# A change to a kernel

A Trainium2 kernel in raw Bass. Each change is traced through the code before it is run; then its result is given, and at the end why.

## The inputs

The reference program's inputs, by name, type and shape:

~~~text
x: float32 [6250, 512]
src: int32 [100000]
dst: int32 [100000]
node_vec1: float32 [6250, 1]
L0_gnn_W1: float32 [512, 8]
L0_gnn_b1: float32 [8]
L0_gnn_gamma: float32 [8]
L0_gnn_beta: float32 [8]
L0_gnn_W2: float32 [8, 512]
L0_gnn_b2: float32 [512]
L0_ffn_w_gate: float32 [1408, 512]
L0_ffn_w_up: float32 [1408, 512]
L0_ffn_w_down: float32 [512, 1408]
L1_gnn_alpha: float32 []
L1_gnn_W: float32 [512, 512]
L1_gnn_b: float32 [512]
L1_ffn_switch_w: float32 [16, 512]
L1_ffn_switch_b: float32 [16]
L1_ffn_expert_w: float32 [16, 512, 512]
L1_ffn_expert_b: float32 [16, 512]
~~~

## The kernel

This version passes the check below. Parts that the changes do not touch are left out, as marked.

~~~python
import concourse.bass as bass
from concourse import mybir
from contextlib import ExitStack
F32 = mybir.dt.float32
F32R = mybir.dt.float32r
BF16 = mybir.dt.bfloat16
F16 = mybir.dt.float16
I32 = mybir.dt.int32
I16 = mybir.dt.int16
U32 = mybir.dt.uint32
ALU = mybir.AluOpType
ACT = mybir.ActivationFunctionType
AX = mybir.AxisListType.X
ds = bass.ds
P = 128
# ... lines 16 to 23 left out
EP = 112
C = EB * EP
U = 20
# ... lines 27 to 29 left out
CU = -(-C // U)
CV = C // V
CX = C + U - 1
BY_U = -(-(1 << 16) // U)
assert all(n * BY_U >> 16 == n // U for n in range(C + 2 * U))
Q = 4
CQ = C // Q
# ... lines 37 to 58 left out
    def step(self, ins):
        ins.then_inc(self.sem, 1)
        if self.i is None:
            self.n += 1
            self.eng.wait_ge(self.sem, self.n)
        else:
            self.k += 1
            self.eng.wait_ge(self.sem, self.i * self.per + (self.start + self.k))
def bc(ap, shape):
    return ap.to_broadcast(list(shape))
def wait_alone(eng, sem, value, fence):
    eng.wait_ge(sem, value)
    eng.sem_inc(fence, 1)
def gather_units(nc, pool, table, srcT, msg, landed, msg_ready):
    def arrived(u):
        pool.wait_ge(landed[u % 2], (u // 2 + 1) * V * 16)
        pool.sem_inc(msg_ready, V // VS)
    for u in range(CV):
        for c in range(u * V, (u + 1) * V):
            nc.gpsimd.indirect_dma_start(msg[:, c, :], None, table,
                                         bass.IndirectOffsetOnAxis(ap=srcT[:, c:c + 1], axis=0)).then_inc(landed[u % 2], 16)
        if u > 0:
            arrived(u - 1)
    arrived(CV - 1)
def tile_range(eng, ranges, t, rows):
    top = {0: (0, C - 1), 1: (1, CU + 1), 2: (1, C // VS + U // VS), 3: (0, NT * (CU + 1))}
    return [eng.value_load(ranges[0:1, j, ds(t, 1)], min_val=top[j][0], max_val=top[j][1]) for j in rows]
def chunk_at(nc, first, b, k, size):
    at = nc.s_assert_within(first + b * U + k, 0, CX - size, skip_runtime_bounds_check_because=
                            "first + units * U <= CX, as block A computes the ranges")
    return ds(at, size)
def build_unit(nc, dve, t, ranges, dstT, tiota, onehot, msg, rest, mstage, split, ready, used, msg_ready):
    c0, units, rows, before = tile_range(dve, ranges, t, (0, 1, 2, 3))
    with dve.Fori(0, units) as b:
        dve.wait_ge(msg_ready, rows + b * (U // VS))
        dve.wait_ge(used, before + b + 1)
        at = chunk_at(nc, c0, b, 0, U)
        hi, mid, lo = (mstage[:, :, j * H:(j + 1) * H] for j in range(3))
        nc.vector.tensor_copy(hi, msg[:, at, :]).then_inc(split, 1)
        dve.wait_ge(split, (before + b) * 3 + 1)
        nc.vector.tensor_tensor(rest[:], msg[:, at, :], hi, ALU.subtract).then_inc(split, 1)
        dve.wait_ge(split, (before + b) * 3 + 2)
# ... lines 101 to 107 stand in the diff
    units, before = tile_range(pe, ranges, t, (1, 3))
    nc.tensor.matmul(acc, identb[:], zerob[:, 0:H3], start=True, stop=False)
    with pe.Fori(0, units) as b:
        pe.wait_ge(ready, before + b + 1)
        for k in range(U):
            last = nc.tensor.matmul(acc, onehot[:, k, :], mstage[:, k, :], start=False, stop=False)
        last.then_inc(used, 1)
    return nc.tensor.matmul(acc, identb[:], zerob[:, 0:H3], start=False, stop=True)
def sum_columns(nc, pe, t, ranges, own, mstage, identb, zerob, acc, onehot, ready, used):
    units, before = tile_range(pe, ranges, t, (1, 3))
    for j in range(COLS):
        nc.tensor.matmul(acc[j * HX:(j + 1) * HX, :], own if j == 0 else zerob[:], identb[:], start=True, stop=False)
    with pe.Fori(0, units) as b:
        pe.wait_ge(ready, before + b + 1)
        for k in range(U):
            j = k % COLS
            last = nc.tensor.matmul(acc[j * HX:j * HX + H3, :], mstage[:, k, :], onehot[:, k, :], start=False, stop=False)
        last.then_inc(used, 1)
    for j in range(COLS):
        last = nc.tensor.matmul(acc[j * HX:(j + 1) * HX, :], zerob[:], identb[:], start=False, stop=True)
    return last
GROUPS = ((0, 1, 2, 3), (4, 5, 6))
def groups(loop, part):
    def run(steps, body, g):
        ks = GROUPS[g]
        for step, j in steps:
            if j is None:
                step(body, g)
            elif j < len(ks):
                step(body, ks[j], j)
# ... lines 138 to 192 left out
def program(nc, x, src, dst, node_vec, W1, b1, gamma, beta, W2, b2, w_gate, w_up, w_down,
            alpha, Wg, bg, switch_w, switch_b, expert_w, expert_b, out):
    with ExitStack() as whole:
        def sb(ctx, name, shape, dt):
            return ctx.enter_context(nc.sbuf_tensor(name, shape, dt))
        def pb(ctx, name, shape, dt):
            return ctx.enter_context(nc.psum_tensor(name, shape, dt))
# ... lines 200 to 223 left out
        iota = sb(whole, "iota", [P, P], F32)
# ... lines 225 to 239 left out
        with ExitStack() as ctx:
# ... lines 241 to 273 left out
            pT = [pb(ctx, f"pT{i}", [P, D], F32) for i in range(2)]
            pH = pb(ctx, "pH", [P, 512], F32)
            pD = pb(ctx, "pD", [P, 512], F32)
            pL = [pb(ctx, f"pL{i}", [P, 512], F32) for i in range(2)]
# ... lines 278 to 306 left out
            def _(pool):
# ... lines 308 to 314 left out
                nc.gpsimd.iota(iota[:], [[1, P]], base=0, channel_multiplier=0,
                               allow_small_or_imprecise_dtypes=True)
                nc.gpsimd.iota(cid[:, 0, :], [[1, EB]], base=1, channel_multiplier=EB,
                               allow_small_or_imprecise_dtypes=True)
                nc.gpsimd.iota(cid[:, 1, :], [[-1, EB]], base=1000, channel_multiplier=-EB,
# ... lines 320 to 322 left out
            def _(dve):
# ... lines 324 to 336 left out
                tiles = bc(iota[0:EP, 0:NT].unsqueeze(1), full)
                own.step(nc.vector.tensor_tensor(pres[:, 0], bc(mm[:, 0, :].unsqueeze(2), full), tiles, ALU.is_le))
                own.step(nc.vector.tensor_tensor(pres[:, 1], bc(mm[:, 1, :].unsqueeze(2), full), tiles, ALU.is_ge))
                own.step(nc.vector.tensor_tensor(pres[:, 2], pres[:, 0], pres[:, 1], ALU.mult))
                for j in range(2):
                    own.step(nc.vector.tensor_tensor(pres[:, 0], pres[:, 2], bc(cid[:, j, :].unsqueeze(2), full), ALU.mult))
# ... lines 343 to 361 left out
                own.step(nc.vector.tensor_scalar_min(r[2], r[2], float(C - 1)))
                own.step(nc.vector.tensor_sub(r[3], r[0], r[2]))
                own.step(nc.vector.tensor_scalar(r[3], r[3], 1.0, float(U - 1), ALU.max, ALU.add))
                own.step(nc.vector.tensor_scalar_add(r[4], r[2], float(U + VS - 1)))
                own.step(nc.vector.tensor_scalar_mul(r[3], r[3], float(BY_U)))
# ... lines 367 to 382 left out
                def histogram(i, m):
                    n, h = i * HG + m, m % 2
                    dve.wait_ge(s["hist_used"], n + 1)
                    nc.vector.tensor_tensor(
                        ol[:, h, :, :], bc(iota[:].unsqueeze(1), (P, HU, P)),
                        bc(lo_f[:, ds(n * HU, HU)].unsqueeze(2), (P, HU, P)), ALU.is_equal).then_inc(s["ol"], 1)
                    nc.vector.tensor_tensor(
                        oh[:, h, :, :], bc(iota[:, 0:NT].unsqueeze(1), (P, HU, NT)),
                        bc(hiT_f[:, ds(n * HU, HU)].unsqueeze(2), (P, HU, NT)), ALU.is_equal).then_inc(s["oh"], 1)
# ... lines 392 to 421 left out
                own.step(nc.vector.tensor_tensor(hid[:], h1[:], bc(dinv[:].unsqueeze(2), (P, NT, H)), ALU.mult))
# ... lines 423 to 472 left out
                def layer1(i, k):
                    if k == 0:
                        pe.wait_ge(s["h_used"], i + 1)
                    pe.wait_ge(s["xT"], i * G + (k + 1))
                    for c in range(DK):
                        last = nc.tensor.matmul(pH[:, k * H:(k + 1) * H], xT[:, k % 2, c * P:(c + 1) * P], w1[:, c, :],
                                                start=(c == 0), stop=(c == DK - 1))
                    last.then_inc(s["h_ps"], 1)
                def histogram(i, m):
                    pe.wait_ge(s["ol"], i * HG + (m + 1))
                    pe.wait_ge(s["oh"], i * HG + (m + 1))
                    for c in range(HU):
                        last = nc.tensor.matmul(pD[:, 0:NT], ol[:, m % 2, c, :], oh[:, m % 2, c, :], start=False, stop=False)
                    last.then_inc(s["hist_used"], 1)
                with pe.Fori(0, G) as i:
                    histogram(i, 0)
                    histogram(i, 1)
                    turn(i, 0)
                    for k in range(G):
                        if k + 1 < G:
                            turn(i, k + 1)
                        layer1(i, k)
                        if k % 2 == 0:
                            histogram(i, 2 + k // 2)
                    for m in range(2 + -(-G // 2), HG):
                        histogram(i, m)
                nc.tensor.matmul(pD[:, 0:NT], identb[:], zeros[:], start=False, stop=True).then_inc(s["hist"], 1)
        ffn = whole.enter_context(ExitStack())
        wgu = [sb(ffn, f"wgu_{n}", [P, 2 * FB, DK, P], F32R) for n in ("hi", "lo")]
        msg = sb(ffn, "msg", [P, CX, H], F32)
# ... lines 503 to 509 stand in the diff
            "tail split d_wq d_ps d_hi d_lo d_out".split())}
        w_in = [sem(f"b_w_in{j}") for j in range(2)]
        wd_in = sem("b_wd_in")
        landed = [sem(f"b_landed{h}") for h in range(2)]
        with ExitStack() as ctx:
            wraw = sb(ctx, "wraw", [P, 2, DK, P], F32)
            wq = sb(ctx, "wq", [P, 2, 2, DK, P], F32)
            wdraw = sb(ctx, "wdraw", [P, FB, P], F32)
            wdq = sb(ctx, "wdq", [P, 2, FB, P], F32)
            wdT = sb(ctx, "wdT", [P, 2, FB, P], F32R)
            sc = sb(ctx, "sc", [P, 3, FB], F32)
            vec = sb(ctx, "vec", [P, 3, H], F32)
            agg = sb(ctx, "agg", [P, NT, H], F32)
            sq = sb(ctx, "sq", [P, NT, H], F32)
            mean = sb(ctx, "mean", [P, NT], F32)
            var = sb(ctx, "bvar", [P, NT], F32)
            rstd = sb(ctx, "rstd", [P, NT], F32)
            nw = sb(ctx, "bnw", [P, NT], F32)
            rest = sb(ctx, "rest", [P, 2, NT * H], F32)
            sig = sb(ctx, "bsig", [P, 1], F32)
            zeros = sb(ctx, "zeros", [P, D], F32)
            units = sb(ctx, "units", [1, 3, CQ], I32)
            ext = sb(ctx, "ext", [1, 2, C], F32)
            ur = sb(ctx, "ur", [1, 5, CQ], F32)
            tr = sb(ctx, "tr", [1, 6, NT], F32)
            ti = sb(ctx, "ti", [1, 2, NT], I32)
# ... lines 536 to 541 stand in the diff
                sp.wait_ge(s["zero"], 1)
                with sp.Fori(0, (SLOTS + P) // P) as i:
                    sp.dma_start(expert_rows[ds(i * P, P), :], zeros[:]).then_inc(s["zeroed"], 16)
                rest_rows = (SLOTS + P) % P
                sp.dma_start(expert_rows[SLOTS + P - rest_rows:SLOTS + P, :], zeros[0:rest_rows, :]).then_inc(s["zeroed"], 16)
                sp.dma_start(ext[0:1, :, :], extremes.rearrange("(a m) c -> a m c", a=1)).then_inc(s["ext_in"], 16)
                sp.dma_start(tr[0:1, 0, :], lasts).then_inc(s["ext_in"], 16)
                for j, v in enumerate((b1, gamma, beta)):
                    sp.dma_start(vec[:, j, :], v.partition_broadcast(P)).then_inc(s["small_in"], 16)
                with sp.Fori(0, FB) as i:
                    for j, w in enumerate((w_gate, w_up)):
                        wait_alone(sp, s["wq"], i * 2 + (j + 1), s["fence_sp"])
                        sp.dma_start(wraw[:, j, :, :].rearrange("p a b -> p (a b)"), w[ds(i * P, P), :]).then_inc(w_in[j], 16)
                with sp.Fori(0, DK) as i:
                    wait_alone(sp, s["d_wq"], i + 1, s["fence_sp"])
                    sp.dma_start(wdraw[:].rearrange("p a b -> p (a b)"), w_down[ds(i * P, P), :]).then_inc(wd_in, 16)
                    wait_alone(sp, s["d_lo"], (i + 1) * 3 + 1, s["fence_sp"])
                    for j in range(2):
                        sp.dma_start(wd_rows[:, :, j, ds(i * P, P)].rearrange("b f o -> f b o"),
                                     wdT[:, j, :, :].bitcast(F32)).then_inc(s["d_out"], 16)
                    wait_alone(sp, s["d_out"], (i + 1) * 32, s["fence_sp"])
                sp.wait_ge(s["tables"], 1)
                sp.dma_start(units_row, units[:]).then_inc(s["tables_out"], 16)
                sp.wait_ge(s["tables_out"], 16)
                sp.wait_ge(s["zeroed"], ((SLOTS + P) // P + 1) * 16)
                sp.wait_ge(s["hid2"], 1)
                sp.dma_start(hid2_rows.rearrange("(t p) f -> p t f", p=P), hid[:]).then_inc(s["stored"], 16)
                sp.wait_ge(s["stored"], 16)
            @block.gpsimd
            def _(pool):
                nc.gpsimd.memset(msg[:, C:CX, :], 0.0).then_inc(s["tail"], 1)
                pool.wait_ge(s["tail"], 1)
                gather_units(nc, pool, hid1_rows, srcT, msg, landed, s["msg"])
                pool.sem_inc(s["msg"], U // VS)
            @block.vector
            def _(dve):
# ... lines 578 to 582 left out
                def quantize(w, q, n):
# ... lines 584 to 589 left out
                    own.step(nc.vector.tensor_tensor(q[0], w, bc(over.unsqueeze(2), full), ALU.is_gt))
                    own.step(nc.vector.tensor_tensor(q[1], w, bc(under.unsqueeze(2), full), ALU.is_lt))
                    own.step(nc.vector.tensor_tensor(q[0], q[0], q[1], ALU.subtract))
                    return nc.vector.tensor_tensor(q[0], q[0], bc(scale.unsqueeze(2), full), ALU.mult)
# ... lines 594 to 597 left out
                        quantize(wraw[:, j], [wq[:, j, 0], wq[:, j, 1]], DK).then_inc(s["wq"], 1)
                        dve.wait_ge(s["wq"], i * 2 + (j + 3))
                    for j in range(2):
                        dve.wait_ge(s["hi"], i * 2 + (j + 1))
                        at = wgu[1][:, ds(i + j * FB, 1)].rearrange("p a b c -> p (a b) c")
                        hi = wgu[0][:, ds(i + j * FB, 1)].rearrange("p a b c -> p (a b) c").bitcast(F32)
                        nc.vector.tensor_tensor(at, pW[j][:], hi, ALU.subtract).then_inc(s["lo_done"], 1)
                own.end(FB)
                with dve.Fori(0, DK) as i:
                    own.body(i, 7)
                    dve.wait_ge(wd_in, (i + 1) * 16)
                    quantize(wdraw[:], [wdq[:, 0], wdq[:, 1]], FB).then_inc(s["d_wq"], 1)
                    dve.wait_ge(s["d_wq"], i + 2)
                    for m in range(3):
                        g = slice(4 * m, min(4 * m + 4, FB))
                        dve.wait_ge(s["d_hi"], i * 3 + (m + 1))
                        nc.vector.tensor_tensor(wdT[:, 1, g, :], pW[m % 2][:, 0:g.stop - g.start, :],
                                                wdT[:, 0, g, :].bitcast(F32), ALU.subtract).then_inc(s["d_lo"], 1)
                own.end(DK)
                dve.wait_ge(s["ext_in"], 32)
                u = [ur[0:1, j, :] for j in range(5)]
                own.step(nc.vector.memset(ur[:], float(NT - 1)))
                own.step(nc.vector.tensor_reduce(u[0][:, 0:CQ], ext[0:1, 0, :].rearrange("a (u q) -> a u q", q=Q), AX, ALU.min))
                own.step(nc.vector.tensor_reduce(u[1][:, 0:CQ], ext[0:1, 1, :].rearrange("a (u q) -> a u q", q=Q), AX, ALU.max))
                own.step(nc.vector.tensor_scalar_min(ur[0:1, 0:2, :], ur[0:1, 0:2, :], float(NT - 1)))
                own.step(nc.vector.tensor_sub(u[1], u[1], u[0]))
                own.step(nc.vector.tensor_scalar_add(u[1], u[1], 1.0))
                own.step(nc.vector.tensor_copy(units[0:1, 0:2, :], ur[0:1, 0:2, :]))
                own.step(nc.vector.tensor_copy(u[2], u[1]))
                a, b = scan(nc, own, u, 2, 3, CQ, ALU.add)
# ... lines 628 to 639 stand in the diff
                dve.wait_ge(s["agg_used"], NT + 1)
                dve.wait_ge(s["small_in"], 48)
                full = (P, NT, H)
                b1_, gamma_, beta_ = (bc(vec[:, j, :].unsqueeze(1), full) for j in range(3))
                def tt(o, a, b, op):
                    own.step(nc.vector.tensor_tensor(o, a, b, op))
                per_node = lambda v: bc(v[:].unsqueeze(2), full)
                tt(agg[:], agg[:], hid[:], ALU.add)
                tt(agg[:], agg[:], per_node(dinv), ALU.mult)
                tt(agg[:], agg[:], b1_, ALU.add)
                own.step(nc.vector.tensor_reduce(mean[:], agg[:], AX, ALU.add))
                own.step(nc.vector.tensor_scalar_mul(mean[:], mean[:], 1.0 / H))
                tt(agg[:], agg[:], per_node(mean), ALU.subtract)
                tt(sq[:], agg[:], agg[:], ALU.mult)
                own.step(nc.vector.tensor_reduce(var[:], sq[:], AX, ALU.add))
                own.step(nc.vector.tensor_scalar(var[:], var[:], 1.0 / H, EPS, ALU.mult, ALU.add))
                nc.vector.memset(sig[:], 0.0).then_inc(s["var"], 1)
                dve.wait_ge(s["std"], 1)
                newton(nc, own, rstd[:], var[:], nw[:])
                tt(agg[:], agg[:], per_node(rstd), ALU.mult)
                tt(agg[:], agg[:], gamma_, ALU.mult)
                tt(agg[:], agg[:], beta_, ALU.add)
                own.step(nc.vector.tensor_scalar_max(agg[:], agg[:], 0.0))
                tt(hid[:], agg[:], per_node(dinv), ALU.mult)
                dve.sem_inc(s["hid2"], 1)
                own.step(nc.vector.memset(own3[:], 0.0))
                split3(nc, own, own3, hid, rest)
                for j in range(3):
                    own.step(nc.vector.tensor_copy(own3[:, :, H3 + j], degroot[:]))
                    if j < 2:
# ... lines 670 to 685 left out
            def _(pe):
# ... lines 687 to 705 left out
                with pe.Fori(0, NT) as t:
                    pe.wait_ge(s["agg_used"], t + 1)
                    sum_rows(nc, pe, t, ranges, mstage, identb, zerob, acc, onehot,
                             s["onehot"], s["used"]).then_inc(s["agg"], 1)
        next_stage()
        s = {n: sem("c_" + n) for n in (
            "small_in nv_clear msg fence fence_sp fence_pe fence_dve onehot used split agg own_rows aggT conv relu "
            "x1 var std rs xn xT_ps xT_hi xT_lo gate_ps up_ps silu hmul h_hi h_lo down x2 var2 std2 rs2 "
# ... lines 714 to 716 left out
        x2_out = [sem(f"c_x2_out{k}") for k in range(G)]
        row_out = sem("c_row_out")
        wd_in = [sem(f"c_wd_in{j}") for j in range(2)]
        with ExitStack() as ctx:
            xr = sb(ctx, "xr", [P, G, D], F32)
            xn = sb(ctx, "xn", [P, 2, D], F32)
            xT = [sb(ctx, f"xT{g}", [P, 2, DK, len(ks) * P], F32R) for g, ks in enumerate(GROUPS)]
            hT = sb(ctx, "hT", [P, 2, 2, 4 * P], F32R)
            sil = sb(ctx, "sil", [P, 4 * P], F32)
            wd = sb(ctx, "wd", [P, 2, 2, D], F32R)
            w2b = sb(ctx, "w2b", [P, D], F32)
            own_rows = sb(ctx, "own_rows", [P, 4, HX], BF16)
            small = sb(ctx, "small", [P, NT + 4 + 4 * 16], F32)
            taken = [0]
            def part(name, *shape):
                n = 1
                for size in shape:
                    n *= size
                at = small[:, taken[0]:taken[0] + n]
                taken[0] += n
                names = "abc"[:len(shape)]
                return at.rearrange(f"p ({' '.join(names)}) -> p {' '.join(names)}", **dict(zip(names, shape))) if len(shape) > 1 else at
            nv = part("node_vec", NT)
            pair = sb(ctx, "pair", [P, 2, D], F16)
            spare4 = part("a step between", 4)
            aggT = sb(ctx, "aggT", [P, 4, P], F32)
            st = part("statistics", 4, 6)
            mv = part("mean and variance", 2, 4, 2)
            var = part("variance", 2, 4)
            rs = part("scale and bias", 2, 4, 2)
# ... lines 747 to 756 stand in the diff
                if not isinstance(i, int) or i * G + k >= n:
                    eng.wait_ge(s[name], i * G + (k - n + 1))
            def steps_before(i, g, f):
                return i * (2 * FB) + (g * FB + f)
            @block.gpsimd
            def _(pool):
                gather_units(nc, pool, hid2_rows, srcT, msg, landed, s["msg"])
                pool.sem_inc(s["msg"], U // VS)
            @block.sync
            def _(sp):
                def load_x(i, k):
                    last = isinstance(i, int) and i * G + k == NT - 1
                    rows = LAST if last else P
                    sp.dma_start(xr[0:rows, k, :], x[ds((i * G + k) * P, rows), :]).then_inc(x_in[k], 16)
                full = (NT - 1) * P
                sp.wait_ge(s["nv_clear"], 1)
                for j in range(COLS):
                    for m in range(3):
                        at = j * HX + m * H
                        sp.dma_start(w2b[at:at + H, :], W2).then_inc(s["small_in"], 16)
                for m in range(3):
                    sp.dma_start(w2b[H3 + m:H3 + m + 1, :], b2.rearrange("(a n) -> a n", a=1)).then_inc(s["small_in"], 16)
                sp.dma_start(nv[:, 0:NT - 1], node_vec[0:full, :].rearrange("(t p) a -> p (t a)", p=P)).then_inc(s["small_in"], 16)
                sp.dma_start(nv[0:LAST, NT - 1:NT], node_vec[full:N, :]).then_inc(s["small_in"], 16)
                for k in range(G):
                    load_x(0, k)
                def gate(i, g, f):
                    step, slot = steps_before(i, g, f), (g * FB + f) % 2
                    wait_alone(sp, s["down"], step + 1, s["fence_sp"])
                    sp.dma_start(wd[:, slot, :, :].bitcast(F32), wd_rows[f]).then_inc(wd_in[slot], 16)
                def rows(i, k, j):
                    T = i * G + k
                    wait_alone(sp, s["x2"], T + 2, s["fence_sp"])
                    sp.dma_start(x2_rows[ds(T * P, P), :], xr[:, k, :]).then_inc(x2_out[k], 16)
                    wait_alone(sp, s["row_lo"], T + 2, s["fence_sp"])
                    sp.dma_start(xn2_rows[ds(T * P, P), :], pair[:].rearrange("p a b -> p (a b)")).then_inc(row_out, 16)
                    wait_alone(sp, row_out, T * 16 + 16, s["fence_sp"])
                    sp.sem_inc(s["row_stored"], 1)
                    if not isinstance(i, int) or i < G - 1:
                        wait_alone(sp, x2_out[k], (i + 1) * 16, s["fence_sp"])
                        load_x(i + 1, k)
                groups(sp.Fori, Part(gate=gate, rows=rows))
                for k in range(G):
                    sp.wait_ge(x2_out[k], G * 16)
            @block.tensor
            def _(pe):
                for n in ("used", "silu", "hmul", "xT_lo"):
                    pe.sem_inc(s[n], 1)
                pe.sem_inc(s["down"], 2)
                pe.wait_ge(s["small_in"], SMALL_IN)
# ... lines 807 to 820 stand in the diff
                    wait_alone(pe, s["xn"], T + 1, s["fence_pe"])
                    wait_alone(pe, s["xT_lo"], T + 1, s["fence_pe"])
                    for c in range(DK):
                        last = nc.tensor.transpose(pB[:, c, :], xn[:, j % 2, c * P:(c + 1) * P], ident[:])
                    last.then_inc(s["xT_ps"], 1)
                def hidden(ps, i, g, f, which):
                    hi, lo = (w[:, which * FB + f] for w in wgu)
                    x_hi, x_lo = xT[g][:, 0], xT[g][:, 1]
                    n = len(GROUPS[g]) * P
                    terms = [(w, v, c) for c in range(DK) for w, v in ((hi, x_hi), (hi, x_lo), (lo, x_hi))]
                    for m, (w, v, c) in enumerate(terms):
                        last = nc.tensor.matmul(ps[:, 0:n], w[:, c, :], v[:, c, :], start=(m == 0), stop=(m == len(terms) - 1))
                    return last
                def gate(i, g, f):
                    if f == 0:
                        wait_alone(pe, s["xT_lo"], i * G + (GROUPS[g][-1] + 2), s["fence_pe"])
                    wait_alone(pe, s["silu"], steps_before(i, g, f) + 1, s["fence_pe"])
                    hidden(pG, i, g, f, 0).then_inc(s["gate_ps"], 1)
                def up(i, g, f):
                    wait_alone(pe, s["hmul"], steps_before(i, g, f) + 1, s["fence_pe"])
                    hidden(pU, i, g, f, 1).then_inc(s["up_ps"], 1)
                def down(i, g, f):
                    step = steps_before(i, g, f)
                    slot = (g * FB + f) % 2
                    if f == 0:
                        wait_alone(pe, s["x2"], i * G + GROUPS[g][0] + 1, s["fence_pe"])
                    wait_alone(pe, wd_in[slot], (i * FB + ((g * FB + f) // 2 + 1)) * 16, s["fence_pe"])
                    wait_alone(pe, s["h_lo"], step + 2, s["fence_pe"])
                    for j in range(len(GROUPS[g])):
                        h_hi, h_lo = (hT[:, slot, m, j * P:(j + 1) * P] for m in range(2))
                        for m, (h, w) in enumerate(((h_hi, 0), (h_hi, 1), (h_lo, 0))):
                            last = nc.tensor.matmul(acc4[j][:], h, wd[:, slot, w, :], start=(f == 0 and m == 0),
                                                    stop=(f == FB - 1 and m == 2))
                    last.then_inc(s["down"], 1)
                groups(pe.Fori, Part(sums=sums, layer1=layer1, turn=turn, gate=gate, up=up, down=down))
            @block.scalar
            def _(act):
                act.sem_inc(s["h_lo"], 1)
                act.sem_inc(s["x2"], 1)
                act.sem_inc(s["row_stored"], 1)
                act.sem_inc(s["row_lo"], 1)
                def sums(i, k, j):
                    T = i * G + k
                    act.wait_ge(s["agg"], T + 1)
                    before_tile(act, "conv", i, k, 3)
                    nc.scalar.copy(aggT[:, j, :], acc).then_inc(s["aggT"], 1)
                def layer1(i, k, j):
                    T = i * G + k
                    act.wait_ge(s["conv"], T + 1)
                    if j >= 2:
                        act.wait_ge(s["x1"], T - 1)
                    elif not (isinstance(i, int) and i == 0 and k < 4):
                        act.wait_ge(s["row_lo"], T - j - (2 if k < 4 else 3))
                    nc.scalar.activation(xn[:, j % 2, :], pB_flat, ACT.Relu, scale=dinv[:, ds(T, 1)]).then_inc(s["relu"], 1)
                def scale(i, g):
                    n = len(GROUPS[g])
                    act.wait_ge(s["var"], i * 2 + (g + 1))
                    nc.scalar.activation(rs[:, 0, 0:n, 0], var[:, 0, 0:n], ACT.Sqrt).then_inc(s["std"], 1)
                def norm(i, k, j):
                    T, g = i * G + k, int(k >= 4)
                    act.wait_ge(s["rs"], i * 2 + (g + 1))
                    if j >= 2:
                        act.wait_ge(s["xT_ps"], T - 1)
                    nc.scalar.activation(xn[:, j % 2, :], xr[:, k, :], ACT.Identity, bias=rs[:, 0, j, 1:2],
                                         scale=rs[:, 0, j, 0:1]).then_inc(s["xn"], 1)
                def turn(i, k, j):
                    T, g = i * G + k, int(k >= 4)
                    act.wait_ge(s["xT_ps"], T + 1)
                    nc.scalar.copy(xT[g][:, 0, :, j * P:(j + 1) * P], pB[:]).then_inc(s["xT_hi"], 1)
                def gate(i, g, f):
                    step, n = steps_before(i, g, f), len(GROUPS[g]) * P
                    act.wait_ge(s["h_lo"], step + 1)
                    act.wait_ge(s["gate_ps"], step + 1)
                    nc.scalar.activation(sil[:, 0:n], pG[:, 0:n], ACT.Silu).then_inc(s["silu"], 1)
                def up(i, g, f):
                    step, n, slot = steps_before(i, g, f), len(GROUPS[g]) * P, (g * FB + f) % 2
                    act.wait_ge(s["hmul"], step + 2)
                    act.wait_ge(s["down"], step + 1)
                    nc.scalar.copy(hT[:, slot, 0, 0:n], sil[:, 0:n]).then_inc(s["h_hi"], 1)
                def scale_rows(i, g):
                    n = len(GROUPS[g])
                    act.wait_ge(s["var2"], i * 2 + (g + 1))
                    nc.scalar.activation(rs[:, 1, 0:n, 0], var[:, 1, 0:n], ACT.Sqrt).then_inc(s["std2"], 1)
                def rows(i, k, j):
                    T, g = i * G + k, int(k >= 4)
                    act.wait_ge(s["rs2"], i * 2 + (g + 1))
                    act.wait_ge(s["row_lo"], T + 1)
                    act.wait_ge(s["row_stored"], T + 1)
                    nc.scalar.activation(xn[:, j % 2, :], xr[:, k, :], ACT.Identity, bias=rs[:, 1, j, 1:2],
                                         scale=rs[:, 1, j, 0:1]).then_inc(s["xn2"], 1)
                    act.wait_ge(s["xn2"], T + 1)
                    nc.scalar.copy(pair[:, 0, :], xn[:, j % 2, :]).then_inc(s["row_hi"], 1)
                groups(act.Fori, Part(sums=sums, layer1=layer1, scale=scale, norm=norm, turn=turn, gate=gate, up=up,
                                      scale_rows=scale_rows, rows=rows))
# ... lines 915 to 921 stand in the diff
                    T = i * G + k
# ... lines 923 to 929 stand in the diff
                        dve.wait_ge(s["small_in"], SMALL_IN)
                    dve.wait_ge(s["relu"], T + 1)
                    dve.wait_ge(x_in[k], (i + 1) * 16)
                    nc.vector.scalar_tensor_tensor(xr[:, k, :], xn[:, j % 2, :], nv[:, ds(T, 1)], xr[:, k, :],
                                                   ALU.mult, ALU.add).then_inc(s["x1"], 1)
                def stats_of(g, m, ready):
                    ks = GROUPS[g]
                    for j, k in enumerate(ks):
                        last = nc.vector.bn_stats(st[:, j, :], xr[:, k, :])
                    own.step(last)
                    dve.sem_inc(s["fence_dve"], 1)
                    for j, k in enumerate(ks):
                        last = nc.vector.bn_aggr(mv[:, m, j, :], st[:, j, :])
                    own.step(last)
                    own.step(nc.vector.tensor_scalar_add(var[:, m, 0:len(ks)], mv[:, m, 0:len(ks), 1], EPS))
                    dve.sem_inc(ready, 1)
                def scales_of(g, m, done):
                    n = len(GROUPS[g])
                    newton(nc, own, rs[:, m, 0:n, 0], var[:, m, 0:n], spare4[:, 0:n])
                    own.step(nc.vector.scalar_tensor_tensor(rs[:, m, 0:n, 1], mv[:, m, 0:n, 0], -1.0, rs[:, m, 0:n, 0],
                                                            ALU.mult, ALU.mult))
                    dve.sem_inc(done, 1)
                def stats(i, g):
                    dve.wait_ge(s["x1"], i * G + (GROUPS[g][-1] + 1))
                    dve.wait_ge(s["xT_lo"], i * G + (GROUPS[g][0] + 1))
                    stats_of(g, 0, s["var"])
                def scale(i, g):
                    dve.wait_ge(s["std"], i * 2 + (g + 1))
                    scales_of(g, 0, s["rs"])
                def turn(i, k, j):
                    T, g = i * G + k, int(k >= 4)
                    dve.wait_ge(s["xT_hi"], T + 1)
                    nc.vector.tensor_tensor(xT[g][:, 1, :, j * P:(j + 1) * P], pB[:],
                                            xT[g][:, 0, :, j * P:(j + 1) * P].bitcast(F32), ALU.subtract).then_inc(s["xT_lo"], 1)
                def up(i, g, f):
                    step, n, slot = steps_before(i, g, f), len(GROUPS[g]) * P, (g * FB + f) % 2
# ... lines 966 to 972 left out
                def residual(i, g):
                    dve.wait_ge(s["down"], steps_before(i, g, FB) + 2)
                    for j, k in enumerate(GROUPS[g]):
                        last = nc.vector.tensor_tensor(xr[:, k, :], xr[:, k, :], acc4[j][:], ALU.add).then_inc(s["x2"], 1)
                    dve.wait_ge(s["x2"], i * G + (GROUPS[g][-1] + 2))
# ... lines 978 to 989 left out
        ffn.close()
        convs.close()
        next_stage()
        s = {n: sem("d_" + n) for n in (
            "tables_in w_in small_in idx fence fence_sp fence_pe fence_dve fence_act rows_ready rows_used oh_ready mm_done added loaded loads "
            "const wT_ps wT scaled aT_ps aT conv x3 var std rs xf xT_ps xT logits lg_done lg expd onehot cum placed "
# ... lines 996 to 1000 left out
        with ExitStack() as ctx:
# ... lines 1002 to 1045 left out
            pV = pb(ctx, "pV", [P, 2, D], F32)
            pT = [pb(ctx, f"pT3{j}", [P, DK, P], F32) for j in range(2)]
            pX = [pb(ctx, f"pX3{j}", [P, DK, P], F32) for j in range(2)]
            pW = [pb(ctx, f"pW3{j}", [P, D], F32) for j in range(2)]
# ... lines 1050 to 1060 left out
            def third(loop, tile, early, late, enter, leave):
# ... lines 1062 to 1064 left out
                def body(i):
                    fixed = isinstance(i, int)
# ... lines 1067 to 1117 left out
            def _(pool):
                own = Steps(pool, s["pool"])
                nc.gpsimd.iota(iotah[:], [[1, P]], base=0, channel_multiplier=0, allow_small_or_imprecise_dtypes=True)
                nc.gpsimd.iota(bases[:], [[P, NT]], base=0, channel_multiplier=0, allow_small_or_imprecise_dtypes=True)
                nc.gpsimd.iota(trash[:], [[0, 1]], base=SLOTS, channel_multiplier=1, allow_small_or_imprecise_dtypes=True)
# ... lines 1123 to 1176 left out
            def _(pe):
# ... lines 1178 to 1191 left out
                for n in ("aT_ps", "conv", "xT_ps", "logits"):
# ... lines 1193 to 1201 left out
                with pe.Fori(0, CQ // 4) as i:
                    for h in range(4):
                        u = i * 4 + h
                        tiles, visits = unit_at(pe, u, (1, 2))
                        pe.reg_mov(free, 1)
                        wait_alone(pe, s["rows_ready"], u + 1, s["fence_pe"])
                        with pe.Fori(0, tiles) as k:
                            wait_alone(pe, s["oh_ready"], visits + k + 1, s["fence_pe"])
                            wait_alone(pe, s["added"], value(pe, free), s["fence_pe"])
                            visit(h)
                            pe.reg_mov(free, visits + k + 3)
                def turn_sums(i, k):
                    T = i * G + k
                    wait_alone(pe, s["scaled"], T + 1, s["fence_pe"])
                    wait_alone(pe, s["aT"], T + before(k), s["fence_pe"])
# ... lines 1217 to 1219 left out
                def convolve(i, k):
                    T = i * G + k
                    wait_alone(pe, s["aT"], T + (1 + FREE), s["fence_pe"])
                    wait_alone(pe, s["x3"], T + before(k), s["fence_pe"])
                    for c in range(DK):
                        last = nc.tensor.matmul(pW[k % 2][:], aT[:, k % 2, c, :], wgT[:, c, :], start=(c == 0), stop=(c == DK - 1))
                    last.then_inc(s["conv"], 1)
                def turn(i, k):
                    T = i * G + k
                    wait_alone(pe, s["xf"], T + 1, s["fence_pe"])
                    wait_alone(pe, s["xT"], T + before(k), s["fence_pe"])
# ... lines 1231 to 1233 left out
                def logits(i, k):
                    T = i * G + k
                    wait_alone(pe, s["xT"], T + (1 + FREE), s["fence_pe"])
                    if k == 0:
                        wait_alone(pe, s["lg"], i + 1, s["fence_pe"])
# ... lines 1239 to 1242 left out
                def cumulate(i, _):
                    wait_alone(pe, s["onehot"], i + 1, s["fence_pe"])
# ... lines 1245 to 1251 left out
            def _(act):
# ... lines 1253 to 1259 left out
                def sums_out(i, k):
                    T = i * G + k
                    act.wait_ge(s["aT_ps"], T + (1 + FREE))
                    act.wait_ge(s["conv"], T + before(k))
# ... lines 1264 to 1294 left out
            def _(dve):
# ... lines 1296 to 1322 left out
                with dve.Fori(0, CQ // 4) as i:
                    for h in range(4):
                        u = i * 4 + h
                        first, tiles, visits = unit_at(dve, u, (0, 1, 2))
                        dve.reg_mov(made, 1)
                        with dve.Fori(0, tiles) as k:
                            tile = within(first + k, NT - 1)
                            wait_alone(dve, s["mm_done"], value(dve, made), s["fence_dve"])
                            nc.vector.scalar_tensor_tensor(
                                oh[:, h % 2], bc(iotah[:].unsqueeze(1), (P, Q, P)), bases[:, ds(tile, 1)],
                                bc(dstF[:, ds(u * Q, Q)].unsqueeze(2), (P, Q, P)), ALU.add, ALU.is_equal).then_inc(s["oh_ready"], 1)
# ... lines 1334 to 1338 left out
                tiles, visits = unit_at(dve, CQ - 1, (1, 2))
                add_pending(visits + tiles - 1)
                wait_alone(dve, s["added"], visits + tiles + 2, s["fence_dve"])
# ... lines 1342 to 1346 left out
                def residual(i, k):
# ... lines 1348 to 1353 left out
                    wait_alone(dve, s["conv"], T + (1 + FREE), s["fence_dve"])
# ... lines 1355 to 1370 left out
                routes_of = bc(iota[:, 0:NX].unsqueeze(1), full)
                def routes(i, _):
                    wait_alone(dve, s["logits"], i * G + (G + FREE), s["fence_dve"])
                    own.step(nc.vector.tensor_tensor(lg[:], pR.rearrange("p (a b) -> p a b", b=NX), bc(swb[:].unsqueeze(1), full), ALU.add))
                    dve.sem_inc(s["lg"], 1)
                    own.step(nc.vector.tensor_reduce(top[:], lg[:], AX, ALU.max))
                    own.step(nc.vector.tensor_tensor(lg[:], lg[:], bc(top[:].unsqueeze(2), full), ALU.subtract))
                    dve.sem_inc(s["lg_done"], 1)
                    own.step(nc.vector.tensor_scalar(other[:], lg[:], 0.0, float(NX), ALU.is_lt, ALU.mult))
                    own.step(nc.vector.tensor_tensor(other[:], other[:], routes_of, ALU.add))
                    own.step(nc.vector.tensor_reduce(rt[:], other[:], AX, ALU.min))
                    own.step(nc.vector.tensor_tensor(oh16[:], routes_of, bc(rt[:].unsqueeze(2), full), ALU.is_equal))
                    own.step(nc.vector.tensor_copy(oh16b[:], oh16[:]))
                    dve.sem_inc(s["onehot"], 1)
                def place(i, _):
# ... lines 1386 to 1395 left out
                    own.step(nc.vector.tensor_scalar(c[1], c[0], float(CAP), None, ALU.is_le))
                    own.step(nc.vector.scalar_tensor_tensor(c[2], rt[:], float(CAP), c[0], ALU.mult, ALU.add))
# ... lines 1398 to 1417 left out
        s = {n: sem("e_" + n) for n in (
            "y_free y_stored wT_ps wT xT_ps xT y y_ps fence_sp fence_pe fence_dve".split())}
# ... lines 1420 to 1423 left out
        with ExitStack() as ctx:
# ... lines 1425 to 1430 left out
            pWT = [pb(ctx, f"pWT{j}", [P, DK, P], F32) for j in range(2)]
            pXT = [pb(ctx, f"pXT{j}", [P, DK, P], F32) for j in range(2)]
            pY = [pb(ctx, f"pY{j}", [P, D], F32) for j in range(2)]
# ... lines 1434 to 1466 left out
            def _(pe):
# ... lines 1468 to 1471 left out
                with pe.Fori(0, NX // 2) as i:
                    for j in range(2):
                        e = i * 2 + j
                        wait_alone(pe, w_in[j], (i + 1) * 16, s["fence_pe"])
                        for c in range(DK):
                            wait_alone(pe, s["wT"], e * DK + (c + 1), s["fence_pe"])
# ... lines 1478 to 1480 left out
                        def product(m):
                            n = sizes[m]
                            wait_alone(pe, s["xT"], e * ET + (m + 3), s["fence_pe"])
                            if m == 0:
                                wait_alone(pe, s["wT"], e * DK + (DK + 2), s["fence_pe"])
                            wait_alone(pe, s["y"], e * ET + (m + 1), s["fence_pe"])
# ... lines 1487 to 1490 left out
                        for m, n in enumerate(sizes):
                            wait_alone(pe, r_in[m], (e + 1) * 16, s["fence_pe"])
                            wait_alone(pe, s["xT"], e * ET + (m + 1), s["fence_pe"])
# ... lines 1494 to 1616 left out
~~~

## The check

Each version is built for the chip and then run in the instruction-level simulator with its race detector on. The run must end, and the outputs must be finite and agree with the reference within bounds. A version can fail by a data race, a semaphore race, a deadlock, NaN or inf, wrong values, a read of memory that it has not written, or a refusal by the build. The simulator fills memory that was never written with NaN and refuses most reads of bytes that still belong to an earlier tile. The race detector takes semaphore waits and drains, with what follows from them, as order. Queue order serves between TensorE's matmuls and transposes, except in the row-tile case below; on another engine it does not order a compute instruction's write after an earlier compute instruction's read, whatever the distance. It also counts as data races, when nothing orders them, two engines on one PSUM bank and 32-partition quadrant, reads included; two matmuls from different row tiles of one tiling mode into one bank and quadrant; and two Pool instructions in which different Q7 cores both read or both write the same 16 partitions, the cores being counted from each operand's start partition. A wait on an engine's compute instruction covers its earlier compute instructions. Most reads of SBUF or PSUM bytes last written under another tensor's name are refused, padding included.

## Change 1, to the kernel above

~~~diff
--- before.py
+++ after.py
@@ -101,7 +101,7 @@
         nc.vector.tensor_copy(mid, rest[:]).then_inc(split, 1)
         dve.wait_ge(split, (before + b) * 3 + 3)
         nc.vector.tensor_tensor(lo, rest[:], mid, ALU.subtract)
-        nc.vector.tensor_tensor(onehot[:], bc(tiota[:].unsqueeze(1), (P, U, P)),
+        nc.vector.tensor_tensor(onehot[:], bc(tiota.unsqueeze(1), (P, U, P)),
                                 bc(dstT[:, at].unsqueeze(2), (P, U, P)), ALU.is_equal).then_inc(ready, 1)
         dve.wait_ge(ready, before + b + 1)
 def sum_rows(nc, pe, t, ranges, mstage, identb, zerob, acc, onehot, ready, used):
@@ -503,7 +503,6 @@
         onehot = sb(ffn, "onehot", [P, U, P], BF16)
         mstage = sb(ffn, "mstage", [P, U, H3], BF16)
         mrest = sb(ffn, "mrest", [P, U, H], F32)
-        tiota = sb(ffn, "tiota", [P, P], F32)
         next_stage()
         s = {n: sem("b_" + n) for n in (
             "tables tables_out zero zeroed ext_in fence fence_sp small_in wq ps hi lo_done dve msg onehot used agg agg_used var std hid2 stored "
@@ -536,6 +535,7 @@
             pW = [pb(ctx, f"pW{i}", [P, DK, P], F32) for i in range(2)]
             pA = pb(ctx, "pA", [P, 512], F32)
             acc = pA[:, 0:H3]
+            tiota = pb(ctx, "tiles", [P, 512], F32)[:, 0:P]
             block = ctx.enter_context(nc.Block())
             @block.sync
             def _(sp):
@@ -628,12 +628,12 @@
                 own.step(nc.vector.tensor_sub(u[b], u[a], u[1]))
                 own.step(nc.vector.tensor_copy(units[0:1, 2, :], u[b]))
                 dve.sem_inc(s["tables"], 1)
-                own.step(nc.vector.tensor_copy(tiota[:], iota[:]))
+                own.step(nc.vector.tensor_copy(tiota, iota[:]))
                 with dve.Fori(0, NT) as t:
                     own.body(t, 1)
                     build_unit(nc, dve, t, ranges, dstT, tiota, onehot, msg, mrest, mstage, s["split"], s["onehot"], s["used"], s["msg"])
                     dve.wait_ge(s["agg"], t + 1)
-                    own.step(nc.vector.tensor_scalar_add(tiota[:], tiota[:], float(P)))
+                    own.step(nc.vector.tensor_scalar_add(tiota, tiota, float(P)))
                     nc.vector.tensor_reduce(agg[:, ds(t, 1), :].rearrange("p a b -> p (a b)"),
                                             acc.rearrange("p (a f) -> p f a", f=H), AX, ALU.add).then_inc(s["agg_used"], 1)
                 own.end(NT)
@@ -747,10 +747,10 @@
             acc4 = [pb(ctx, f"acc{j}", [P, D], F32) for j in range(4)]
             pG = pb(ctx, "pG", [P, 4 * P], F32)
             pU = pb(ctx, "pU", [P, 4 * P], F32)
-            pA = pb(ctx, "pAc", [P, 512], F32)
             pB = pb(ctx, "pB", [P, DK, P], F32)
             pB_flat = pB[:].rearrange("p a b -> p (a b)")
-            acc = pA[:, 0:P]
+            acc = pB_flat[:, 0:P]
+            tiota = pb(ctx, "tiles_c", [P, 512], F32)[:, 0:P]
             block = ctx.enter_context(nc.Block())
             SMALL_IN = (3 * COLS + 3 + 2) * 16
             def before_tile(eng, name, i, k, n):
@@ -807,14 +807,18 @@
                 def sums(i, k, j):
                     T = i * G + k
                     wait_alone(pe, s["own_rows"], T + 1, s["fence_pe"])
-                    if not (isinstance(i, int) and i == 0 and k == 0):
+                    if j == 0:
+                        wait_alone(pe, s["xT_lo"], T + 1, s["fence_pe"])
+                    else:
                         wait_alone(pe, s["aggT"], T, s["fence_pe"])
                     sum_columns(nc, pe, T, ranges, own_rows[:, j, :], mstage, identb, zerob, acc, onehot,
                                 s["onehot"], s["used"]).then_inc(s["agg"], 1)
                 def layer1(i, k, j):
                     T = i * G + k
-                    wait_alone(pe, s["relu"] if j else s["xT_lo"], T if j else T + 1, s["fence_pe"])
-                    wait_alone(pe, s["aggT"], T + 1, s["fence_pe"])
+                    if j == 0:
+                        wait_alone(pe, s["aggT"], T + len(GROUPS[int(k >= 4)]), s["fence_pe"])
+                    else:
+                        wait_alone(pe, s["relu"], T, s["fence_pe"])
                     nc.tensor.matmul(pB_flat, aggT[:, j, :], w2b[:], start=True, stop=True).then_inc(s["conv"], 1)
                 def turn(i, k, j):
                     T = i * G + k
@@ -915,7 +919,7 @@
             @block.vector
             def _(dve):
                 own = Steps(dve, s["dve"])
-                own.step(nc.vector.tensor_copy(tiota[:], iota[:]))
+                own.step(nc.vector.tensor_copy(tiota, iota[:]))
                 nc.vector.memset(w2b[:], 0.0)
                 nc.vector.memset(nv[:], 0.0).then_inc(s["nv_clear"], 1)
                 def build(i, k, j):
@@ -923,7 +927,7 @@
                     before_tile(dve, "agg", i, k, 3)
                     nc.vector.tensor_copy(own_rows[:, j, :], own3[:, ds(T, 1), :].rearrange("p a b -> p (a b)")).then_inc(s["own_rows"], 1)
                     build_unit(nc, dve, T, ranges, dstT, tiota, onehot, msg, mrest, mstage, s["split"], s["onehot"], s["used"], s["msg"])
-                    own.step(nc.vector.tensor_scalar_add(tiota[:], tiota[:], float(P)))
+                    own.step(nc.vector.tensor_scalar_add(tiota, tiota, float(P)))
                 def layer1(i, k, j):
                     T = i * G + k
                     if isinstance(i, int) and i == 0:
~~~

### Trace

1. The hunks, in order:
   - `build_unit`: `tiota[:]` becomes `tiota`, an access pattern handed in by the caller.
   - Stage b storage: the SBUF tensor `tiota` [P, P] F32 is removed from `ffn`.
   - Stage b PSUM: `tiota` becomes the first 128 columns of a new bank `tiles`.
   - Stage b Vector code: the copy from `iota` and the `+ P` step now write PSUM.
   - Stage c PSUM: the bank `pAc` goes, `acc` becomes `pB_flat[:, 0:P]`, and `tiota` takes the bank `tiles_c`.
   - Stage c PE: `sums` waits `xT_lo >= T + 1` for j = 0 and `aggT >= T` otherwise. `layer1` waits `aggT >= T + len(group)` for j = 0 and `relu >= T` otherwise.
   - Stage c Vector code: the initial copy and the step in `build` write PSUM.

2. Space. D is taken as 512, with `acc4[j]` [P, D] taking a moving operand `wd[..., D]` and `pB` [P, DK, P] viewed as one `pB_flat` target. Stage b then holds `pW` (2 banks), `pA` and `tiles`, which makes 4. Stage c held 4 + `pG` + `pU` + `pAc` + `pB` = 8 and now holds 4 + 1 + 1 + `pB` + `tiles_c` = 8. SBUF shrinks by 512 bytes a partition. PSUM has 8 banks, so both stages fit.

3. Are the new operands legal? The one-hot compare reads `tiota` from PSUM and `dstT` from SBUF. The Trainium skill's PSUM page allows one PSUM tensor input to a VectorE instruction, and this has one. The writes to `tiota` are F32, so the 4-byte write rule holds. The in-place `tensor_scalar_add(tiota, tiota, float(P))` has one tensor input. GpSimd and DMA touch neither bank.

4. Who writes the bytes of `tiles` and `tiles_c` first? In stage b it is `own.step(nc.vector.tensor_copy(tiota, iota[:]))`, before the loop; in stage c the same copy comes right after `own = Steps(...)`. `step` waits for its own increment, so the later compare is ordered. The read columns 0..127 are exactly the written ones, under the same name.

5. Does the `+ P` write overtake the compare that reads `tiota`? The compare increments `ready`, and each unit ends with `dve.wait_ge(ready, before + b + 1)`. The add follows that wait in both stages. Only the Vector engine touches those banks, so no bank conflict arises there.

6. Stage c now shares one bank between sums, layer-1 products and transposes. The first group has ks = (0, 1, 2, 3), i = 0. PE `sums(0, 0, 0)` waits `xT_lo >= 1`, met by the prelude `pe.sem_inc(s[n], 1)`. `sums` for T = 1 waits `aggT >= 1`, T = 2 waits 2, and T = 3 waits 3. Each of these means the ScalarE copy of the previous sum out of the bank has completed, which protects the single accumulator.

7. PE `layer1` for T = 0 now runs `wait_alone(pe, s["aggT"], T + len(GROUPS[int(k >= 4)]), ...)`, that is `aggT >= 0 + 4 = 4`. The purpose is plain: all four sums must have left the bank before `pB_flat` is overwritten. The question is whether the fourth increment of `aggT` can happen before any `layer1`.

8. The only increment of `aggT` is in ScalarE's `sums`: `act.wait_ge(s["agg"], T + 1)`, then `before_tile(act, "conv", i, k, 3)`, then `nc.scalar.copy(aggT[:, j, :], acc).then_inc(s["aggT"], 1)`. The helper reads `if not isinstance(i, int) or i * G + k >= n: eng.wait_ge(s[name], i * G + (k - n + 1))`. With i = 0 and n = 3:
   - k = 0, 1, 2: no wait if i is a Python integer.
   - k = 3: 3 >= 3, so the wait is `conv >= 1`, whether i is a Python integer or a loop value.

   The copies for T = 0, 1, 2 bring `aggT` to 3. The copy for T = 3 is held until `conv` reaches 1.

9. Who raises `conv`? Only `nc.tensor.matmul(pB_flat, aggT[:, j, :], w2b[:], ...).then_inc(s["conv"], 1)` in PE's `layer1`. The PE prelude raises `used`, `silu`, `hmul`, `xT_lo` and `down`; the ScalarE prelude raises `h_lo`, `x2`, `row_stored` and `row_lo`. Neither gives `conv` or `aggT` a credit. The Vector code shown raises neither.

10. So `conv` 0 → 1 needs `layer1` for T = 0, which needs `aggT = 4`. That needs the ScalarE copy for T = 3, which needs `conv = 1`. PE stands at `aggT >= 4` with the value 3, and ScalarE stands at `conv >= 1` with the value 0.

11. Could the left-out order of steps in `groups` break the cycle? If `layer1` 0 were issued before `sums` 3 on PE, PE would stall even earlier with `aggT` at most 3. If it comes after, step 10 applies. No later tile's `layer1` can supply `conv`, because k = 0 comes first in its own step list and PE blocks in issue order. The cycle is between semaphore values and does not depend on the placement.

12. Why did the earlier code get through? Its `layer1` 0 waited only `xT_lo >= 1` and `aggT >= 1`; it ran with three copies done, raised `conv` to 1, and released the fourth copy. The old target T + 1 was compatible with the limit of three tiles ahead, while the new target of four is one beyond it.

13. The other group and later trips, briefly. For k = 4, `layer1` waits `aggT >= 4 + 3 = 7`. ScalarE's T = 6 waits `conv >= 4`, supplied by the first group's four products, so a group of three would pass. In a middle trip, i = 3, k = 3 waits `conv >= 22` while T = 21 `layer1` wants `aggT >= 25`; `conv` is 21 then, so the same cycle returns. The last trip, i = 6, has `conv >= 43` against 42. The first trip already stops.

14. Does the shared bank race before that point? With T = 0..2, the PE start of T + 1 waits for the ScalarE copy of T, and that engine's copy waits on `agg`. The Vector engine does not touch `pB` until the `turn` step, which is never reached. Stage b's `acc` is still its own bank `pA`, and its waits are unchanged.

15. Weighing: the operand moves into PSUM are legal, initialised and ordered, and the bank totals fit. The circular wait between `aggT >= 4` and `conv >= 1` is certain on every schedule and is met in the first group of stage c, before any output of that stage. The forecast is that the run does not end, by a deadlock between PE and ScalarE.

Verdict before the run: it deadlocks (chance of passing: 3 in 100).

### Result

The version deadlocked.

~~~text
DeadlockException: Deadlock detected!
simulate(): machine quiescent with 8 timeline(s) still parked — deadlock:
  Core 0: PE waits for ACT, ACT waits for PE.
  The program has branches, so an instruction said to be still to come may never run.
  Core 0: PE is stuck at I-7739 (EventSemaphore, just before kernel.py:822): c_aggT (Sem112) is 3 and must be >= 4. ACT I-12075 (TensorCopy, kernel.py:870) would add 1, but ACT is stuck at it; 17 more instructions would add to it.
  Core 0: ACT is stuck at I-12075 (TensorCopy, kernel.py:870): c_conv (Sem113) is 0 and must be >= 1. PE I-7740 (Matmult, kernel.py:822) would add 1, but comes 1 instruction after I-7739, where PE is stuck; 20 more instructions would add to it.
  Core 0: SP is stuck at I-6818 (EventSemaphore, just before kernel.py:786): c_down (Sem129) is 2 and must be >= 3. PE I-7919 (Matmult, kernel.py:856) would add 1, but comes 140 instructions after I-7739, where PE is stuck; 65 more instructions would add to it.
  Core 0: PL is stuck at I-16171 (EventSemaphore, just before kernel.py:205): barrier_Pool_Activation_PE_DVE_SP_gather (Sem96) is 0 and must be >= 4. PE I-16164 (Drain, just after kernel.py:856) would add 1, but comes 3480 instructions after I-7739, where PE is stuck; 27 more instructions would add to it.
  Core 0: DVE is stuck at I-13323 (EventSemaphore, just before kernel.py:937): c_relu (Sem114) is 0 and must be >= 1. ACT I-12077 (Activation, kernel.py:878) would add 1, but comes 1 instr
~~~

## Trying a fix

Steps 7 to 10 found it. PE at line 822 has c_aggT (Sem112) at 3 and needs 4; ACT's fourth copy at line 870 has c_conv (Sem113) at 0 and needs 1. ACT's lead must grow from three to four, matching four aggT slots.

~~~diff
--- before.py
+++ after.py
@@ -867,5 +867,5 @@
                     T = i * G + k
                     act.wait_ge(s["agg"], T + 1)
-                    before_tile(act, "conv", i, k, 3)
+                    before_tile(act, "conv", i, k, 4)
                     nc.scalar.copy(aggT[:, j, :], acc).then_inc(s["aggT"], 1)
                 def layer1(i, k, j):
~~~

The fourth copy then needs conv >= i * G, which earlier groups supply. The new limit alone would not protect aggT slots reused after a group of three. There, PE's sums for j = 0 waits xT_lo >= T + 1, behind all earlier turns, and ACT's agg wait covers PE's earlier layer1 reads. The left-out group order and the shared pB bank, not yet exercised past this point, remain the risk. Chance of passing: 89 in 100.

The patched version passed the check.

The passing run confirms that the raised limit ends the circular wait and that the shared bank and reused `aggT` slots hold in the simulator; the patched version was not run on a chip. It cures the fault and gives up no part of the change. Another mend would be to drop that line: ScalarE's `agg` wait already follows the products of the earlier groups, which read the slots last. That variant was not tested.

## Why change 1 failed

The deciding rule comes from the code: two queues stop for good when each one's next wait can be met only by an instruction behind the other's. Before the change, `layer1` asked only for `aggT` >= T + 1, so a lead of three copies was enough. A chip would hang too, since the Trainium skill on debugging hangs lists unsatisfiable semaphore waits as a cause. That is not run.

The trace in hindsight. The forecast of the trace was right, and steps 7 to 10 decided it. Recounted, step 13 also holds: T = 24 needs `conv` 22 with 21 available, T = 45 needs 43 with 42 available, and the group of three passes at 7 and 4. Step 2 takes D as 512 by inference, since its definition is left out. The order inside `groups` is left out too; step 11 shows that the cycle does not rest on it. The failing run left the bank sharing in stage c untested past the sums of the first group, since no `layer1` product was run, while the patched version ran it clean.

To carry over. When a consumer's wait is raised from one item to a whole group, as when an accumulator begins to share a bank, compare the new target with every run-ahead limit on the producer: a limit of three tiles cannot feed a wait for four.
